# A change to a kernel

A Trainium2 kernel in Tile for eight cores. Each change is traced through the code before it is run; then its result is given, and at the end why.

## The inputs

From the reference program:

~~~python
kernel_name = 'mk_cond_seq_d1_seqx_r2_440f1b'
~~~

The reference program's inputs, by name, type and shape, before any split over the cores:

~~~text
x: bfloat16 [8, 512, 576]
cond_1152: bfloat16 [8, 576]
L0_cond_qkv_w: bfloat16 [576, 1728]
L0_cond_qkv_b: bfloat16 [1728]
L0_cond_out_w: bfloat16 [576, 576]
L0_cond_out_b: bfloat16 [576]
L0_cond_w1: bfloat16 [576, 2304]
L0_cond_b1: bfloat16 [2304]
L0_cond_w2: bfloat16 [2304, 576]
L0_cond_b2: bfloat16 [576]
L0_cond_ada_w: bfloat16 [576, 3456]
L0_cond_ada_b: bfloat16 [3456]
~~~

## The kernel

This version passes the check below.

~~~python
from concourse import bass, mybir
from concourse.masks import make_identity
from concourse.libnrt import PhysicalAddress
from concourse.replica_groups import get_dma_mask_from_physical, logical_to_physical_core_id
BF = mybir.dt.bfloat16
F32 = mybir.dt.float32
ACT = mybir.ActivationFunctionType
ALU = mybir.AluOpType
B, T, D, H, HD, E = 8, 512, 576, 16, 36, 4
F = E * D
EPS = 1e-6
KC = [(112 * i, 112) for i in range(4)] + [(448, 128)]
NT = T // 128
NM = F // 128
def input_shard_spec():
    ax = ("core_a", "core_b", "hbm")
    return {"x": (ax, None, None), "cond_1152": (ax, None)}
def kernel(tc, ins, outs):
    nc = tc.nc
    x, c = ins["x"], ins["cond_1152"]
    qkv_w, qkv_b = ins["L0_cond_qkv_w"], ins["L0_cond_qkv_b"]
    out_w, out_b = ins["L0_cond_out_w"], ins["L0_cond_out_b"]
    w1, b1 = ins["L0_cond_w1"], ins["L0_cond_b1"]
    w2, b2 = ins["L0_cond_w2"], ins["L0_cond_b2"]
    ada_w, ada_b = ins["L0_cond_ada_w"], ins["L0_cond_ada_b"]
    out = outs[0]
    def row_ap(src, offset, dims):
        a = src[:].copy()
        return bass.AP(tensor=a.tensor, offset=a.offset + offset, ap=[list(d) for d in dims])
    with (
        tc.sbuf_pool(name="w", bufs=1) as wp,
        tc.sbuf_pool(name="act", bufs=1) as ap_,
        tc.sbuf_pool(name="p", bufs=2) as pp,
        tc.sbuf_pool(name="tmp", bufs=2) as tp,
        tc.psum_pool(name="ps_s", bufs=2) as pss,
        tc.psum_pool(name="ps_p", bufs=4) as psp,
    ):
        vecs = wp.tile([64, 128], BF, name="vecs")
        nc.vector.memset(vecs[:], 0.0)
        xt = wp.tile([128, NT, D], BF, name="xt")
        ada01 = wp.tile([128, 5, 2 * D], BF, name="ada01")
        ada25 = wp.tile([128, 5, 4 * D], BF, name="ada25", tag="big")
        wqkv = wp.tile([128, 5, 3 * D], BF, name="wqkv", tag="wqkv")
        wo = wp.tile([128, 5, D], BF, name="wo")
        w1s = wp.tile([128, 5, F], BF, name="w1s")
        w2s = wp.tile([128, NM, D], BF, name="w2s")
        bc = wp.tile([128, 4, D], BF, name="bc")
        def load_kc(dst, src, c0, c1, eng, d0=None):
            e0 = c0 if d0 is None else d0
            e1 = e0 + c1 - c0
            eng.dma_start(out=dst[:112, 0:4, e0:e1], in_=src[0:448, c0:c1].rearrange("(k p) c -> p k c", p=112))
            eng.dma_start(out=dst[:, 4, e0:e1], in_=src[448:576, c0:c1])
        nc.sync.dma_start(out=xt[:], in_=x[0].rearrange("(p t) d -> p t d", t=NT))
        nc.scalar.dma_start(out=vecs[54:59, :], in_=row_ap(c, 0, [(112, 5), (1, 128)]))
        nc.scalar.dma_start(out=vecs[0:5, :], in_=row_ap(qkv_b, 0, [(108, 5), (1, 128)]))
        nc.scalar.dma_start(out=vecs[5:10, :], in_=row_ap(qkv_b, D, [(108, 5), (1, 128)]))
        nc.scalar.dma_start(out=vecs[10:11, :], in_=row_ap(qkv_b, 540, [(D, 1), (D, 2), (1, 64)]))
        nc.scalar.dma_start(out=vecs[11:16, :], in_=row_ap(qkv_b, 2 * D, [(112, 5), (1, 128)]))
        nc.scalar.dma_start(out=vecs[16:34, :], in_=row_ap(b1, 0, [(128, NM), (1, 128)]))
        for n, m in enumerate((0, 1, 3, 4)):
            nc.scalar.dma_start(out=vecs[34 + 5 * n : 39 + 5 * n, :], in_=row_ap(ada_b, m * D, [(112, 5), (1, 128)]))
        load_kc(ada01, ada_w, 0, 2 * D, nc.sync)
        for j in range(3):
            load_kc(wqkv, qkv_w, j * D, (j + 1) * D, nc.sync)
        load_kc(ada25, ada_w, 2 * D, 6 * D, nc.sync, 0)
        load_kc(wo, out_w, 0, D, nc.sync)
        for n, (src, o) in enumerate(((ada_b, 2 * D), (ada_b, 5 * D), (out_b, 0), (b2, 0))):
            nc.sync.dma_start(out=bc[:, n, :], in_=row_ap(src, o, [(0, 128), (1, D)]))
        load_kc(w1s, w1, 0, F, nc.sync)
        nc.sync.dma_start(out=w2s[:], in_=w2[:, :].rearrange("(k p) c -> p k c", p=128))
        identf = wp.tile([128, 128], F32, name="identf")
        make_identity(nc, identf[:])
        ident = wp.tile([128, 128], BF, name="ident")
        nc.vector.tensor_copy(ident[:], identf[:])
        mask = wp.tile([128, 3], F32, name="mask")
        for g in range(3):
            nc.vector.reduce_sum(mask[:, g : g + 1], identf[:, 36 * g : 36 * g + 36], axis=mybir.AxisListType.X)
        epsb = wp.tile([128, 1], F32, name="epsb")
        nc.vector.memset(epsb[:], EPS)
        nc.scalar.preload_act_table_set("natural_log_exp_and_others")
        vT_ps = psp.tile([128, 64], BF, name="vT_ps", tag="p")
        nc.tensor.transpose(vT_ps[:], vecs[:], ident[:64, :64])
        vT = wp.tile([128, 64], F32, name="vT")
        nc.vector.tensor_copy(vT[:], vT_ps[:])
        cT = vT[:, 54:59]
        sig = wp.tile([128, 5], F32, name="sig")
        nc.scalar.activation(sig[:], cT, ACT.Exp, scale=-1.0)
        nc.vector.tensor_scalar_add(sig[:], sig[:], 1.0)
        nc.vector.reciprocal(sig[:], sig[:])
        sc = wp.tile([128, 5], BF, name="sc")
        nc.vector.tensor_mul(sc[:], sig[:], cT)
        scb = wp.tile([128, 5, 128], BF, name="scb")
        nc.vector.tensor_copy(scb[:], sc[:].unsqueeze(2).broadcast_to([128, 5, 128]))
        def mods_col(name, pair, vrow):
            ps = psp.tile([128, 10], F32, name=name + "_ps", tag="p")
            first = True
            for kk, (k0, kn) in enumerate(KC):
                for n, m in enumerate(pair):
                    for ci, (c0, _) in enumerate(KC):
                        src = ada01 if m < 2 else ada25
                        col = (m if m < 2 else m - 2) * D + c0
                        nc.tensor.matmul(
                            ps[:, n * 5 + ci : n * 5 + ci + 1],
                            src[:kn, kk, col : col + 128],
                            sc[:kn, kk : kk + 1],
                            start=first,
                            stop=kk == 4,
                            skip_group_check=True,
                        )
                        first = False
            r = wp.tile([128, 10], F32, name=name)
            nc.vector.tensor_add(r[:], ps[:], vT[:, vrow : vrow + 10])
            nc.vector.tensor_scalar_add(r[:, 5:10], r[:, 5:10], 1.0)
            return r
        def mods_bc(name, m, brow):
            r = wp.tile([128, D], F32, name=name)
            for hf in range(2):
                ps = psp.tile([128, 288], F32, name=name + "_ps", tag="p")
                for kk, (k0, kn) in enumerate(KC):
                    col = (m - 2) * D + hf * 288
                    nc.tensor.matmul(ps[:], scb[:kn, kk, :], ada25[:kn, kk, col : col + 288], start=kk == 0, stop=kk == 4)
                nc.vector.tensor_add(r[:, hf * 288 : hf * 288 + 288], ps[:], bc[:, brow, hf * 288 : hf * 288 + 288])
            return r
        m01 = mods_col("m01", (0, 1), 34)
        def layer_norm(src, t, name):
            st = tp.tile([128, 2, 6], F32, name=name + "_st")
            for hf in range(2):
                nc.vector.bn_stats(st[:, hf, :], src[:, hf * 288 : hf * 288 + 288])
            mv = tp.tile([128, 2], F32, name=name + "_mv")
            nc.vector.bn_aggr(mv[:], st[:])
            lv = tp.tile([128, 1], F32, name=name + "_lv")
            nc.scalar.activation(lv[:], mv[:, 1:2], ACT.Ln, bias=epsb[:])
            rs = tp.tile([128, 1], F32, name=name + "_rs")
            nc.scalar.activation(rs[:], lv[:], ACT.Exp, scale=-0.5)
            xn = ap_.tile([128, D], BF, name=f"{name}_xn{t}", tag=f"xn{t}")
            nc.vector.tensor_scalar(xn[:], src, mv[:, 0:1], rs[:], ALU.subtract, ALU.mult)
            return xn
        def to_dT(xns, dst, evac):
            for kk, (k0, kn) in enumerate(KC):
                ps = psp.tile([128, T], BF, name="tps", tag="p")
                for t in range(NT):
                    nc.tensor.transpose(ps[:kn, t * 128 : t * 128 + 128], xns[t][:, k0 : k0 + kn], ident[:])
                evac(kk, kn, dst[:kn, kk, :], ps[:kn, :])
        xns = [layer_norm(xt[:, t, :], t, "ln1") for t in range(NT)]
        yT = ap_.tile([128, 5, T], BF, name="yT", tag="yT")
        def evac1(kk, kn, dst, ps):
            nc.vector.tensor_scalar(dst, ps, m01[:kn, 5 + kk : 6 + kk], m01[:kn, kk : kk + 1], ALU.mult, ALU.add)
        to_dT(xns, yT, evac1)
        qT = ap_.tile([128, 6, T], BF, name="qT", tag="qT")
        kTm = ap_.tile([128, H, T], BF, name="kTm", tag="kTm")
        nc.gpsimd.memset(kTm[:, 15, :], 0.0)
        V = ap_.tile([128, NT, H, HD + 1], BF, name="V", tag="V")
        nc.gpsimd.memset(V[:, :, :, HD : HD + 1], 1.0)
        w16 = wp.tile([128, 5, 128], BF, name="w16")
        nc.gpsimd.memset(w16[:], 0.0)
        for n in range(2):
            nc.gpsimd.tensor_copy(w16[:112, 0:4, 64 * n : 64 * n + 36], wqkv[:112, 0:4, n * D + 540 : n * D + 576])
            nc.gpsimd.tensor_copy(w16[:, 4, 64 * n : 64 * n + 36], wqkv[:, 4, n * D + 540 : n * D + 576])
        def proj(lhs_of):
            ps = psp.tile([128, T], F32, name="proj", tag="p")
            for kk, (k0, kn) in enumerate(KC):
                nc.tensor.matmul(ps[:], lhs_of(kk, kn), yT[:kn, kk, :], start=kk == 0, stop=kk == 4)
            return ps
        def qk_tile(i):
            if i < 5:
                ps = proj(lambda kk, kn: wqkv[:kn, kk, 108 * i : 108 * i + 128])
                nc.vector.tensor_scalar_add(qT[:, i, :], ps[:], vT[:, i : i + 1])
                ps = proj(lambda kk, kn: wqkv[:kn, kk, D + 108 * i : D + 108 * i + 128])
                kf = tp.tile([128, T], BF, name="kf")
                nc.vector.tensor_scalar_add(kf[:], ps[:], vT[:, 5 + i : 6 + i])
                for g in range(3):
                    nc.gpsimd.tensor_scalar_mul(kTm[:, 3 * i + g, :], kf[:], mask[:, g : g + 1])
            else:
                ps = proj(lambda kk, kn: w16[:kn, kk, :])
                nc.vector.tensor_scalar_add(qT[:, 5, :], ps[:], vT[:, 10:11])
                nc.vector.tensor_scalar_add(kTm[0:36, 15, :], ps[64:100, :], vT[64:100, 10:11])
        def v_tile(t):
            for hf in range(2):
                ps = psp.tile([128, 288], F32, name="vps", tag="p")
                for kk, (k0, kn) in enumerate(KC):
                    c0 = 2 * D + hf * 288
                    nc.tensor.matmul(ps[:], yT[:kn, kk, t * 128 : t * 128 + 128], wqkv[:kn, kk, c0 : c0 + 288], start=kk == 0, stop=kk == 4)
                nc.vector.tensor_copy(V[:, t, 8 * hf : 8 * hf + 8, 0:HD], ps[:].rearrange("p (h d) -> p h d", d=HD))
        attn = ap_.tile([128, NT, H, HD], BF, name="attn")
        def scores(u):
            P = pp.tile([128, NT, 2, T], BF, name="P")
            for kt in range(NT):
                s = pss.tile([128, 2, T], F32, name="s")
                for hh in range(2):
                    h = 2 * u + hh
                    nc.tensor.matmul(s[:, hh, :], kTm[:, h, kt * 128 : kt * 128 + 128], qT[:, h // 3, :], start=True, stop=True)
                nc.scalar.activation(P[:, kt], s[:], ACT.Exp, scale=1.0 / 6.0)
            return P
        def pv(u, P):
            o = psp.tile([128, NT, 2, HD + 1], F32, name="o", tag="p")
            for hh in range(2):
                for qt in range(NT):
                    for kt in range(NT):
                        nc.tensor.matmul(o[:, qt, hh, :], P[:, kt, hh, qt * 128 : qt * 128 + 128], V[:, kt, 2 * u + hh, :], start=kt == 0, stop=kt == 3)
            rz = tp.tile([128, NT, 2, 1], F32, name="rz")
            nc.vector.reciprocal(rz[:], o[:, :, :, HD : HD + 1])
            nc.vector.tensor_mul(attn[:, :, 2 * u : 2 * u + 2, :], o[:, :, :, 0:HD], rz[:].broadcast_to([128, NT, 2, HD]))
        qk_tile(0)
        Ps = {0: scores(0)}
        for t in range(NT):
            v_tile(t)
        need = {1: 1, 3: 2, 4: 3, 6: 4, 7: 5}
        m2 = m34 = m5 = None
        for u in range(1, 8):
            if u in need:
                qk_tile(need[u])
            Ps[u] = scores(u)
            pv(u - 1, Ps.pop(u - 1))
            if u == 4:
                m34 = mods_col("m34", (3, 4), 44)
            if u == 5:
                m2 = mods_bc("m2", 2, 0)
            if u == 6:
                m5 = mods_bc("m5", 5, 1)
        pv(7, Ps.pop(7))
        xb = ap_.tile([128, NT, D], F32, name="xb")
        bo2 = wp.tile([128, D], F32, name="bo2")
        nc.gpsimd.tensor_mul(bo2[:], m2[:], bc[:, 2, :])
        b2m = wp.tile([128, D], F32, name="b2m")
        nc.gpsimd.tensor_mul(b2m[:], m5[:], bc[:, 3, :])
        for t in range(NT):
            nc.gpsimd.tensor_add(xb[:, t, :], xt[:, t, :], bo2[:])
        aT = ap_.tile([128, 5, T], BF, name="aT", tag="qT")
        atn = attn[:].rearrange("p t h d -> p t (h d)")
        def evac2(kk, kn, dst, ps):
            nc.vector.tensor_scalar_add(dst, ps, vT[:kn, 11 + kk : 12 + kk])
        to_dT([atn[:, t, :] for t in range(NT)], aT, evac2)
        x2 = ap_.tile([128, NT, D], F32, name="x2")
        xn2 = []
        for t in range(NT):
            for hf in range(2):
                ps = psp.tile([128, 288], F32, name="ops", tag="p")
                sl = slice(hf * 288, hf * 288 + 288)
                for kk, (k0, kn) in enumerate(KC):
                    nc.tensor.matmul(ps[:], aT[:kn, kk, t * 128 : t * 128 + 128], wo[:kn, kk, sl], start=kk == 0, stop=kk == 4)
                nc.vector.tensor_mul(x2[:, t, sl], ps[:], m2[:, sl])
            nc.vector.tensor_add(x2[:, t, :], x2[:, t, :], xb[:, t, :])
            xn2.append(layer_norm(x2[:, t, :], t, "ln2"))
            nc.gpsimd.tensor_add(xb[:, t, :], x2[:, t, :], b2m[:])
        y2T = ap_.tile([128, 5, T], BF, name="y2T", tag="yT")
        def evac3(kk, kn, dst, ps):
            nc.vector.tensor_scalar(dst, ps, m34[:kn, 5 + kk : 6 + kk], m34[:kn, kk : kk + 1], ALU.mult, ALU.add)
        to_dT(xn2, y2T, evac3)
        hT = wp.tile([128, NM, T], BF, name="hT", tag="big")
        for mt in range(NM):
            ps = psp.tile([128, T], F32, name="hps", tag="p")
            for kk, (k0, kn) in enumerate(KC):
                nc.tensor.matmul(ps[:], w1s[:kn, kk, mt * 128 : mt * 128 + 128], y2T[:kn, kk, :], start=kk == 0, stop=kk == 4)
            nc.scalar.activation(hT[:, mt, :], ps[:], ACT.Gelu_apprx_tanh, bias=vT[:, 16 + mt : 17 + mt])
        fin = ap_.tile([128, NT, D], BF, name="fin", tag="V")
        rA = wp.tile([128, 2, 7, D], BF, name="rA", tag="wqkv")
        rB = ap_.tile([128, 2, 7, D], BF, name="rB", tag="kTm")
        nc.gpsimd.memset(rA[:], 0.0)
        nc.gpsimd.memset(rB[:], 0.0)
        recv = [rA[:, 0], rA[:, 1], rB[:, 0], rB[:, 1]]
        for t in range(NT):
            f = tp.tile([128, D], F32, name="f")
            for hf in range(2):
                sl = slice(hf * 288, hf * 288 + 288)
                ps = psp.tile([128, 288], F32, name="fps", tag="p")
                for mt in range(NM):
                    nc.tensor.matmul(ps[:], hT[:, mt, t * 128 : t * 128 + 128], w2s[:, mt, sl], start=mt == 0, stop=mt == NM - 1)
                nc.vector.tensor_mul(f[:, sl], ps[:], m5[:, sl])
            nc.vector.tensor_add(fin[:, t, :], f[:], xb[:, t, :])
        ov = out.rearrange("b (p t) d -> b p t d", t=NT)
        nc.sync.dma_start(out=ov[0], in_=fin[:])
        with tc.collective(replica_groups=[list(range(8))], shared_outs=[rA[:], rB[:]], sems=NT) as cc:
            for arm in tc.SwitchCoreId([mybir.EngineType.Pool], n=128):
                r = arm.logical % 8
                tgt = PhysicalAddress.from_phys(logical_to_physical_core_id(arm.logical - r), arm.pa.node_id)
                if r:
                    mask_ = get_dma_mask_from_physical(arm.pa.phys, tgt.phys)
                    for t in range(NT):
                        cc.remote_dma(recv[t][:, r - 1, :], fin[:, t, :], remote_sem=cc.sems[t], pid=tgt.pnc, routing_id=tgt.rid, dma_engine_mask=mask_)
                else:
                    cc.wait_entry_barrier(synchronizes=[])
                    for t in range(NT):
                        n = 0
                        for s in range(1, 8):
                            sp = logical_to_physical_core_id(arm.logical + s)
                            n += bin(get_dma_mask_from_physical(sp, arm.pa.phys)).count("1")
                        cc.wait_inc(cc.sems[t], n, acquire=[recv[t]])
        for t in range(NT):
            nc.sync.dma_start(out=ov[1:8, :, t, :].rearrange("b p d -> p b d"), in_=recv[t])
~~~

## The check

Each version is built for the chip and then run in the instruction-level simulator with its race detector on. The run must end, and the outputs must be finite and agree with the reference within bounds. A version can fail by a data race, a semaphore race, a deadlock, NaN or inf, wrong values, a read of memory that it has not written, or a refusal by the build. The simulator fills memory that was never written with NaN and refuses most reads of bytes that still belong to an earlier tile. Tile gives a tile its slot at its first write; tiles of one tag take their slots in the order in which the code first writes them, while other ready work may be reordered; a deadlock over slots is found when the kernel is built. The race detector takes semaphore waits and drains, with what follows from them, as order. Queue order serves between TensorE's matmuls and transposes, except in the row-tile case below; on another engine it does not order a compute instruction's write after an earlier compute instruction's read, whatever the distance. It also counts as data races, when nothing orders them, two engines on one PSUM bank and 32-partition quadrant, reads included; two matmuls from different row tiles of one tiling mode into one bank and quadrant; and two Pool instructions in which different Q7 cores both read or both write the same 16 partitions, the cores being counted from each operand's start partition. A wait on an engine's compute instruction covers its earlier compute instructions. Most reads of SBUF or PSUM bytes last written under another tensor's name are refused, padding included.

## Change 1, to the kernel above

~~~diff
--- before.py
+++ after.py
@@ -4,6 +4,8 @@
 from concourse.replica_groups import get_dma_mask_from_physical, logical_to_physical_core_id
 BF = mybir.dt.bfloat16
 F32 = mybir.dt.float32
+I32 = mybir.dt.int32
+AX = mybir.AxisListType.X
 ACT = mybir.ActivationFunctionType
 ALU = mybir.AluOpType
 B, T, D, H, HD, E = 8, 512, 576, 16, 36, 4
@@ -12,6 +14,7 @@
 KC = [(112 * i, 112) for i in range(4)] + [(448, 128)]
 NT = T // 128
 NM = F // 128
+LIMIT = 70.0 * 6.0
 def input_shard_spec():
     ax = ("core_a", "core_b", "hbm")
     return {"x": (ax, None, None), "cond_1152": (ax, None)}
@@ -30,12 +33,12 @@
     with (
         tc.sbuf_pool(name="w", bufs=1) as wp,
         tc.sbuf_pool(name="act", bufs=1) as ap_,
-        tc.sbuf_pool(name="p", bufs=2) as pp,
+        tc.sbuf_pool(name="p", bufs=3) as pp,
         tc.sbuf_pool(name="tmp", bufs=2) as tp,
         tc.psum_pool(name="ps_s", bufs=2) as pss,
         tc.psum_pool(name="ps_p", bufs=4) as psp,
     ):
-        vecs = wp.tile([64, 128], BF, name="vecs")
+        vecs = wp.tile([96, 128], BF, name="vecs")
         nc.vector.memset(vecs[:], 0.0)
         xt = wp.tile([128, NT, D], BF, name="xt")
         ada01 = wp.tile([128, 5, 2 * D], BF, name="ada01")
@@ -51,38 +54,40 @@
             eng.dma_start(out=dst[:112, 0:4, e0:e1], in_=src[0:448, c0:c1].rearrange("(k p) c -> p k c", p=112))
             eng.dma_start(out=dst[:, 4, e0:e1], in_=src[448:576, c0:c1])
         nc.sync.dma_start(out=xt[:], in_=x[0].rearrange("(p t) d -> p t d", t=NT))
-        nc.scalar.dma_start(out=vecs[54:59, :], in_=row_ap(c, 0, [(112, 5), (1, 128)]))
-        nc.scalar.dma_start(out=vecs[0:5, :], in_=row_ap(qkv_b, 0, [(108, 5), (1, 128)]))
-        nc.scalar.dma_start(out=vecs[5:10, :], in_=row_ap(qkv_b, D, [(108, 5), (1, 128)]))
-        nc.scalar.dma_start(out=vecs[10:11, :], in_=row_ap(qkv_b, 540, [(D, 1), (D, 2), (1, 64)]))
-        nc.scalar.dma_start(out=vecs[11:16, :], in_=row_ap(qkv_b, 2 * D, [(112, 5), (1, 128)]))
-        nc.scalar.dma_start(out=vecs[16:34, :], in_=row_ap(b1, 0, [(128, NM), (1, 128)]))
-        for n, m in enumerate((0, 1, 3, 4)):
-            nc.scalar.dma_start(out=vecs[34 + 5 * n : 39 + 5 * n, :], in_=row_ap(ada_b, m * D, [(112, 5), (1, 128)]))
+        nc.scalar.dma_start(out=vecs[64:69, :], in_=row_ap(c, 0, [(112, 5), (1, 128)]))
+        nc.scalar.dma_start(out=vecs[34:64, :], in_=row_ap(ada_b, 0, [(D, 6), (112, 5), (1, 128)]))
         load_kc(ada01, ada_w, 0, 2 * D, nc.sync)
+        nc.scalar.dma_start(out=vecs[0:10, 0:108], in_=row_ap(qkv_b, 0, [(D, 2), (108, 5), (1, 108)]))
+        for n in range(2):
+            nc.gpsimd.dma_start(out=vecs[10:11, 64 * n : 64 * n + 36], in_=row_ap(qkv_b, n * D + 540, [(36, 1), (1, 36)]))
+        nc.gpsimd.dma_start(out=vecs[11:16, :], in_=row_ap(qkv_b, 2 * D, [(112, 5), (1, 128)]))
+        nc.gpsimd.dma_start(out=vecs[16:34, :], in_=row_ap(b1, 0, [(128, NM), (1, 128)]))
         for j in range(3):
             load_kc(wqkv, qkv_w, j * D, (j + 1) * D, nc.sync)
         load_kc(ada25, ada_w, 2 * D, 6 * D, nc.sync, 0)
-        load_kc(wo, out_w, 0, D, nc.sync)
         for n, (src, o) in enumerate(((ada_b, 2 * D), (ada_b, 5 * D), (out_b, 0), (b2, 0))):
             nc.sync.dma_start(out=bc[:, n, :], in_=row_ap(src, o, [(0, 128), (1, D)]))
+        load_kc(wo, out_w, 0, D, nc.sync)
+        nc.sync.dma_start(out=w2s[:], in_=w2[:, :].rearrange("(k p) c -> p k c", p=128))
         load_kc(w1s, w1, 0, F, nc.sync)
-        nc.sync.dma_start(out=w2s[:], in_=w2[:, :].rearrange("(k p) c -> p k c", p=128))
         identf = wp.tile([128, 128], F32, name="identf")
         make_identity(nc, identf[:])
         ident = wp.tile([128, 128], BF, name="ident")
         nc.vector.tensor_copy(ident[:], identf[:])
-        mask = wp.tile([128, 3], F32, name="mask")
+        mask = wp.tile([128, 4], F32, name="mask")
         for g in range(3):
-            nc.vector.reduce_sum(mask[:, g : g + 1], identf[:, 36 * g : 36 * g + 36], axis=mybir.AxisListType.X)
-        epsb = wp.tile([128, 1], F32, name="epsb")
-        nc.vector.memset(epsb[:], EPS)
+            nc.vector.reduce_sum(mask[:, g : g + 1], identf[:, 36 * g : 36 * g + 36], axis=AX)
+        nc.vector.reduce_sum(mask[:, 3:4], identf[:, 0:108], axis=AX)
+        ones = wp.tile([128, 1], F32, name="ones")
+        nc.gpsimd.memset(ones[:], 1.0)
+        nhalf = wp.tile([128, 1], F32, name="nhalf")
+        nc.gpsimd.memset(nhalf[:], -0.5)
         nc.scalar.preload_act_table_set("natural_log_exp_and_others")
-        vT_ps = psp.tile([128, 64], BF, name="vT_ps", tag="p")
-        nc.tensor.transpose(vT_ps[:], vecs[:], ident[:64, :64])
-        vT = wp.tile([128, 64], F32, name="vT")
+        vT_ps = psp.tile([128, 96], BF, name="vT_ps", tag="p")
+        nc.tensor.transpose(vT_ps[:], vecs[:], ident[:96, :96])
+        vT = wp.tile([128, 96], F32, name="vT")
         nc.vector.tensor_copy(vT[:], vT_ps[:])
-        cT = vT[:, 54:59]
+        cT = vT[:, 64:69]
         sig = wp.tile([128, 5], F32, name="sig")
         nc.scalar.activation(sig[:], cT, ACT.Exp, scale=-1.0)
         nc.vector.tensor_scalar_add(sig[:], sig[:], 1.0)
@@ -91,7 +96,7 @@
         nc.vector.tensor_mul(sc[:], sig[:], cT)
         scb = wp.tile([128, 5, 128], BF, name="scb")
         nc.vector.tensor_copy(scb[:], sc[:].unsqueeze(2).broadcast_to([128, 5, 128]))
-        def mods_col(name, pair, vrow):
+        def mods_col(name, pair):
             ps = psp.tile([128, 10], F32, name=name + "_ps", tag="p")
             first = True
             for kk, (k0, kn) in enumerate(KC):
@@ -109,6 +114,7 @@
                         )
                         first = False
             r = wp.tile([128, 10], F32, name=name)
+            vrow = 34 + 5 * pair[0]
             nc.vector.tensor_add(r[:], ps[:], vT[:, vrow : vrow + 10])
             nc.vector.tensor_scalar_add(r[:, 5:10], r[:, 5:10], 1.0)
             return r
@@ -121,36 +127,43 @@
                     nc.tensor.matmul(ps[:], scb[:kn, kk, :], ada25[:kn, kk, col : col + 288], start=kk == 0, stop=kk == 4)
                 nc.vector.tensor_add(r[:, hf * 288 : hf * 288 + 288], ps[:], bc[:, brow, hf * 288 : hf * 288 + 288])
             return r
-        m01 = mods_col("m01", (0, 1), 34)
+        m01 = mods_col("m01", (0, 1))
         def layer_norm(src, t, name):
             st = tp.tile([128, 2, 6], F32, name=name + "_st")
             for hf in range(2):
                 nc.vector.bn_stats(st[:, hf, :], src[:, hf * 288 : hf * 288 + 288])
             mv = tp.tile([128, 2], F32, name=name + "_mv")
             nc.vector.bn_aggr(mv[:], st[:])
-            lv = tp.tile([128, 1], F32, name=name + "_lv")
-            nc.scalar.activation(lv[:], mv[:, 1:2], ACT.Ln, bias=epsb[:])
             rs = tp.tile([128, 1], F32, name=name + "_rs")
-            nc.scalar.activation(rs[:], lv[:], ACT.Exp, scale=-0.5)
+            nc.gpsimd.tensor_scalar_add(rs[:], mv[:, 1:2], EPS)
+            nc.gpsimd.tensor_tensor(rs[:], rs[:], nhalf[:], ALU.pow)
             xn = ap_.tile([128, D], BF, name=f"{name}_xn{t}", tag=f"xn{t}")
             nc.vector.tensor_scalar(xn[:], src, mv[:, 0:1], rs[:], ALU.subtract, ALU.mult)
             return xn
-        def to_dT(xns, dst, evac):
+        def affine(eng, dst, src, mul, add):
+            if eng == 0:
+                nc.vector.tensor_scalar(dst, src, mul, add, ALU.mult, ALU.add)
+            else:
+                nc.scalar.activation(dst, src, ACT.Identity, bias=add, scale=mul)
+        def to_dT(xns, dst, t0, evac):
+            w = 128 * len(xns)
             for kk, (k0, kn) in enumerate(KC):
-                ps = psp.tile([128, T], BF, name="tps", tag="p")
-                for t in range(NT):
-                    nc.tensor.transpose(ps[:kn, t * 128 : t * 128 + 128], xns[t][:, k0 : k0 + kn], ident[:])
-                evac(kk, kn, dst[:kn, kk, :], ps[:kn, :])
+                ps = psp.tile([128, w], BF, name="tps", tag="p")
+                for t, xn in enumerate(xns):
+                    nc.tensor.transpose(ps[:kn, t * 128 : t * 128 + 128], xn[:, k0 : k0 + kn], ident[:])
+                evac(kk, kn, dst[:kn, kk, t0 * 128 : t0 * 128 + w], ps[:kn, :])
         xns = [layer_norm(xt[:, t, :], t, "ln1") for t in range(NT)]
         yT = ap_.tile([128, 5, T], BF, name="yT", tag="yT")
-        def evac1(kk, kn, dst, ps):
-            nc.vector.tensor_scalar(dst, ps, m01[:kn, 5 + kk : 6 + kk], m01[:kn, kk : kk + 1], ALU.mult, ALU.add)
-        to_dT(xns, yT, evac1)
+        to_dT(xns, yT, 0, lambda kk, kn, dst, ps: affine(kk % 2, dst, ps, m01[:kn, 5 + kk : 6 + kk], m01[:kn, kk : kk + 1]))
         qT = ap_.tile([128, 6, T], BF, name="qT", tag="qT")
         kTm = ap_.tile([128, H, T], BF, name="kTm", tag="kTm")
         nc.gpsimd.memset(kTm[:, 15, :], 0.0)
+        nc.gpsimd.tensor_scalar_add(kTm[:, 15, :], kTm[:, 15, :], identf[:, 108:109])
         V = ap_.tile([128, NT, H, HD + 1], BF, name="V", tag="V")
         nc.gpsimd.memset(V[:, :, :, HD : HD + 1], 1.0)
+        qam = wp.tile([128, 6], F32, name="qam")
+        kam = wp.tile([128, 6], F32, name="kam")
+        nc.vector.memset(kam[:], 0.0)
         w16 = wp.tile([128, 5, 128], BF, name="w16")
         nc.gpsimd.memset(w16[:], 0.0)
         for n in range(2):
@@ -161,114 +174,155 @@
             for kk, (k0, kn) in enumerate(KC):
                 nc.tensor.matmul(ps[:], lhs_of(kk, kn), yT[:kn, kk, :], start=kk == 0, stop=kk == 4)
             return ps
+        def absmax(dst, src):
+            nc.vector.tensor_reduce(dst, src, AX, ALU.max, apply_absolute_value=True)
         def qk_tile(i):
             if i < 5:
                 ps = proj(lambda kk, kn: wqkv[:kn, kk, 108 * i : 108 * i + 128])
-                nc.vector.tensor_scalar_add(qT[:, i, :], ps[:], vT[:, i : i + 1])
+                nc.scalar.activation(qT[:, i, :], ps[:], ACT.Identity, bias=vT[:, i : i + 1], scale=mask[:, 3:4])
+                absmax(qam[:, i : i + 1], qT[:, i, :])
                 ps = proj(lambda kk, kn: wqkv[:kn, kk, D + 108 * i : D + 108 * i + 128])
                 kf = tp.tile([128, T], BF, name="kf")
-                nc.vector.tensor_scalar_add(kf[:], ps[:], vT[:, 5 + i : 6 + i])
+                nc.scalar.activation(kf[:], ps[:], ACT.Identity, bias=vT[:, 5 + i : 6 + i])
                 for g in range(3):
-                    nc.gpsimd.tensor_scalar_mul(kTm[:, 3 * i + g, :], kf[:], mask[:, g : g + 1])
+                    nc.vector.tensor_scalar(kTm[:, 3 * i + g, :], kf[:], mask[:, g : g + 1], identf[:, 108 + g : 109 + g], ALU.mult, ALU.add)
+                absmax(kam[:, i : i + 1], kf[:])
             else:
                 ps = proj(lambda kk, kn: w16[:kn, kk, :])
-                nc.vector.tensor_scalar_add(qT[:, 5, :], ps[:], vT[:, 10:11])
+                nc.scalar.activation(qT[:, 5, :], ps[:], ACT.Identity, bias=vT[:, 10:11])
+                absmax(qam[:, 5:6], qT[:, 5, :])
                 nc.vector.tensor_scalar_add(kTm[0:36, 15, :], ps[64:100, :], vT[64:100, 10:11])
+                absmax(kam[0:36, 5:6], kTm[0:36, 15, :])
         def v_tile(t):
             for hf in range(2):
                 ps = psp.tile([128, 288], F32, name="vps", tag="p")
                 for kk, (k0, kn) in enumerate(KC):
                     c0 = 2 * D + hf * 288
                     nc.tensor.matmul(ps[:], yT[:kn, kk, t * 128 : t * 128 + 128], wqkv[:kn, kk, c0 : c0 + 288], start=kk == 0, stop=kk == 4)
-                nc.vector.tensor_copy(V[:, t, 8 * hf : 8 * hf + 8, 0:HD], ps[:].rearrange("p (h d) -> p h d", d=HD))
+                nc.scalar.copy(V[:, t, 8 * hf : 8 * hf + 8, 0:HD], ps[:].rearrange("p (h d) -> p h d", d=HD))
+        for i in (0, 1, 2, 3, 5, 4):
+            qk_tile(i)
+        qk = wp.tile([128, 6], F32, name="qk")
+        nc.vector.tensor_mul(qk[:], qam[:], kam[:])
+        qkm = wp.tile([128, 3, 6], F32, name="qkm")
+        for g in range(3):
+            nc.vector.tensor_scalar_mul(qkm[:, g, :], qk[:], mask[:, g : g + 1])
+        bound_ps = psp.tile([1, 18], F32, name="bound_ps", tag="p")
+        nc.tensor.matmul(bound_ps[:], ones[:], qkm[:].rearrange("p g i -> p (g i)"), start=True, stop=True)
+        bound = wp.tile([1, 1], F32, name="bound")
+        nc.vector.reduce_max(bound[:], bound_ps[:], axis=AX)
+        safe = wp.tile([1, 1], I32, name="safe")
+        nc.vector.tensor_scalar(safe[:], bound[:], LIMIT, None, ALU.is_le)
+        for t in range(NT):
+            v_tile(t)
+        m2 = mods_bc("m2", 2, 0)
+        safe_r = nc.values_load(
+            safe[:], engines=[mybir.EngineType.PE, mybir.EngineType.DVE], min_val=0, max_val=1,
+            skip_runtime_bounds_check_because="a comparison gives 0 or 1",
+        )
+        with tc.If(safe_r < 1):
+            mx = tp.tile([128, 128], BF, name="mx")
+            nc.vector.memset(mx[:], 0.0)
+            for i in range(6):
+                for qt in range(NT):
+                    sl = slice(qt * 128, qt * 128 + 128)
+                    for g in range(3 if i < 5 else 1):
+                        ps = psp.tile([128, T], F32, name="srow", tag="p")
+                        nc.tensor.matmul(ps[:], qT[:, i, sl], kTm[:, 3 * i + g, :], start=True, stop=True)
+                        nc.vector.tensor_reduce(mx[:, 108 + g : 109 + g], ps[:], AX, ALU.max, negate=True)
+                    mps = psp.tile([128, 128], BF, name="mps", tag="p")
+                    nc.tensor.transpose(mps[:], mx[:], ident[:])
+                    nc.vector.tensor_add(qT[:, i, sl], qT[:, i, sl], mps[:])
+        xb = ap_.tile([128, NT, D], F32, name="xb")
+        bo2 = wp.tile([128, D], F32, name="bo2")
+        for kk, (k0, kn) in enumerate(KC):
+            nc.gpsimd.tensor_mul(wo[:kn, kk, :], wo[:kn, kk, :], m2[:kn, :])
+        nc.gpsimd.tensor_mul(bo2[:], m2[:], bc[:, 2, :])
+        for t in range(NT):
+            nc.gpsimd.tensor_add(xb[:, t, :], xt[:, t, :], bo2[:])
         attn = ap_.tile([128, NT, H, HD], BF, name="attn")
-        def scores(u):
-            P = pp.tile([128, NT, 2, T], BF, name="P")
-            for kt in range(NT):
-                s = pss.tile([128, 2, T], F32, name="s")
+        atn = attn[:].rearrange("p t h d -> p t (h d)")
+        x2 = ap_.tile([128, NT, D], F32, name="x2")
+        aT = ap_.tile([128, 5, T], BF, name="aT")
+        y2T = ap_.tile([128, 5, T], BF, name="y2T", tag="yT")
+        def scores(u, half):
+            P = pp.tile([128, 2, 2, 2, 256], BF, name="P")
+            for kp in range(2):
+                s = pss.tile([128, 2, 2, 256], F32, name="s")
                 for hh in range(2):
                     h = 2 * u + hh
-                    nc.tensor.matmul(s[:, hh, :], kTm[:, h, kt * 128 : kt * 128 + 128], qT[:, h // 3, :], start=True, stop=True)
-                nc.scalar.activation(P[:, kt], s[:], ACT.Exp, scale=1.0 / 6.0)
+                    for k2 in range(2):
+                        kt = 2 * kp + k2
+                        nc.tensor.matmul(s[:, hh, k2, :], kTm[:, h, kt * 128 : kt * 128 + 128], qT[:, h // 3, half * 256 : half * 256 + 256], start=True, stop=True)
+                nc.scalar.activation(P[:, kp], s[:], ACT.Exp, scale=1.0 / 6.0)
             return P
-        def pv(u, P):
-            o = psp.tile([128, NT, 2, HD + 1], F32, name="o", tag="p")
+        def pv(u, half, P):
+            o = psp.tile([128, 2, 2, HD + 1], F32, name="o", tag="p")
             for hh in range(2):
-                for qt in range(NT):
+                for qt in range(2):
                     for kt in range(NT):
-                        nc.tensor.matmul(o[:, qt, hh, :], P[:, kt, hh, qt * 128 : qt * 128 + 128], V[:, kt, 2 * u + hh, :], start=kt == 0, stop=kt == 3)
-            rz = tp.tile([128, NT, 2, 1], F32, name="rz")
+                        nc.tensor.matmul(o[:, qt, hh, :], P[:, kt // 2, hh, kt % 2, qt * 128 : qt * 128 + 128], V[:, kt, 2 * u + hh, :], start=kt == 0, stop=kt == 3)
+            rz = tp.tile([128, 2, 2, 1], F32, name="rz")
             nc.vector.reciprocal(rz[:], o[:, :, :, HD : HD + 1])
-            nc.vector.tensor_mul(attn[:, :, 2 * u : 2 * u + 2, :], o[:, :, :, 0:HD], rz[:].broadcast_to([128, NT, 2, HD]))
-        qk_tile(0)
-        Ps = {0: scores(0)}
+            nc.vector.tensor_mul(attn[:, 2 * half : 2 * half + 2, 2 * u : 2 * u + 2, :], o[:, :, :, 0:HD], rz[:].broadcast_to([128, 2, 2, HD]))
+        def out_proj(half):
+            ts = [2 * half, 2 * half + 1]
+            to_dT([atn[:, t, :] for t in ts], aT, ts[0], lambda kk, kn, dst, ps: nc.vector.tensor_scalar_add(dst, ps, vT[:kn, 11 + kk : 12 + kk]))
+            xn2 = []
+            for t in ts:
+                for hf in range(2):
+                    ps = psp.tile([128, 288], F32, name="ops", tag="p")
+                    sl = slice(hf * 288, hf * 288 + 288)
+                    for kk, (k0, kn) in enumerate(KC):
+                        nc.tensor.matmul(ps[:], aT[:kn, kk, t * 128 : t * 128 + 128], wo[:kn, kk, sl], start=kk == 0, stop=kk == 4)
+                    nc.vector.tensor_add(x2[:, t, sl], ps[:], xb[:, t, sl])
+                xn2.append(layer_norm(x2[:, t, :], t, "ln2"))
+            to_dT(xn2, y2T, ts[0], lambda kk, kn, dst, ps: affine(0, dst, ps, m34[:kn, 5 + kk : 6 + kk], m34[:kn, kk : kk + 1]))
+        pend = None
+        for half in range(2):
+            for u in range(8):
+                P = scores(u, half)
+                if pend is not None:
+                    pv(*pend)
+                pend = (u, half, P)
+                if half == 0 and u == 2:
+                    m5 = mods_bc("m5", 5, 1)
+                    b2m = wp.tile([128, D], F32, name="b2m")
+                    nc.gpsimd.tensor_mul(b2m[:], m5[:], bc[:, 3, :])
+                    for mt in range(NM):
+                        nc.gpsimd.tensor_mul(w2s[:, mt, :], w2s[:, mt, :], m5[:])
+                if half == 0 and u == 5:
+                    m34 = mods_col("m34", (3, 4))
+                if half == 1 and u == 1:
+                    out_proj(0)
+        pv(*pend)
+        out_proj(1)
         for t in range(NT):
-            v_tile(t)
-        need = {1: 1, 3: 2, 4: 3, 6: 4, 7: 5}
-        m2 = m34 = m5 = None
-        for u in range(1, 8):
-            if u in need:
-                qk_tile(need[u])
-            Ps[u] = scores(u)
-            pv(u - 1, Ps.pop(u - 1))
-            if u == 4:
-                m34 = mods_col("m34", (3, 4), 44)
-            if u == 5:
-                m2 = mods_bc("m2", 2, 0)
-            if u == 6:
-                m5 = mods_bc("m5", 5, 1)
-        pv(7, Ps.pop(7))
-        xb = ap_.tile([128, NT, D], F32, name="xb")
-        bo2 = wp.tile([128, D], F32, name="bo2")
-        nc.gpsimd.tensor_mul(bo2[:], m2[:], bc[:, 2, :])
-        b2m = wp.tile([128, D], F32, name="b2m")
-        nc.gpsimd.tensor_mul(b2m[:], m5[:], bc[:, 3, :])
-        for t in range(NT):
-            nc.gpsimd.tensor_add(xb[:, t, :], xt[:, t, :], bo2[:])
-        aT = ap_.tile([128, 5, T], BF, name="aT", tag="qT")
-        atn = attn[:].rearrange("p t h d -> p t (h d)")
-        def evac2(kk, kn, dst, ps):
-            nc.vector.tensor_scalar_add(dst, ps, vT[:kn, 11 + kk : 12 + kk])
-        to_dT([atn[:, t, :] for t in range(NT)], aT, evac2)
-        x2 = ap_.tile([128, NT, D], F32, name="x2")
-        xn2 = []
-        for t in range(NT):
-            for hf in range(2):
-                ps = psp.tile([128, 288], F32, name="ops", tag="p")
-                sl = slice(hf * 288, hf * 288 + 288)
-                for kk, (k0, kn) in enumerate(KC):
-                    nc.tensor.matmul(ps[:], aT[:kn, kk, t * 128 : t * 128 + 128], wo[:kn, kk, sl], start=kk == 0, stop=kk == 4)
-                nc.vector.tensor_mul(x2[:, t, sl], ps[:], m2[:, sl])
-            nc.vector.tensor_add(x2[:, t, :], x2[:, t, :], xb[:, t, :])
-            xn2.append(layer_norm(x2[:, t, :], t, "ln2"))
             nc.gpsimd.tensor_add(xb[:, t, :], x2[:, t, :], b2m[:])
-        y2T = ap_.tile([128, 5, T], BF, name="y2T", tag="yT")
-        def evac3(kk, kn, dst, ps):
-            nc.vector.tensor_scalar(dst, ps, m34[:kn, 5 + kk : 6 + kk], m34[:kn, kk : kk + 1], ALU.mult, ALU.add)
-        to_dT(xn2, y2T, evac3)
         hT = wp.tile([128, NM, T], BF, name="hT", tag="big")
-        for mt in range(NM):
-            ps = psp.tile([128, T], F32, name="hps", tag="p")
-            for kk, (k0, kn) in enumerate(KC):
-                nc.tensor.matmul(ps[:], w1s[:kn, kk, mt * 128 : mt * 128 + 128], y2T[:kn, kk, :], start=kk == 0, stop=kk == 4)
-            nc.scalar.activation(hT[:, mt, :], ps[:], ACT.Gelu_apprx_tanh, bias=vT[:, 16 + mt : 17 + mt])
         fin = ap_.tile([128, NT, D], BF, name="fin", tag="V")
         rA = wp.tile([128, 2, 7, D], BF, name="rA", tag="wqkv")
         rB = ap_.tile([128, 2, 7, D], BF, name="rB", tag="kTm")
-        nc.gpsimd.memset(rA[:], 0.0)
-        nc.gpsimd.memset(rB[:], 0.0)
         recv = [rA[:, 0], rA[:, 1], rB[:, 0], rB[:, 1]]
-        for t in range(NT):
-            f = tp.tile([128, D], F32, name="f")
-            for hf in range(2):
-                sl = slice(hf * 288, hf * 288 + 288)
-                ps = psp.tile([128, 288], F32, name="fps", tag="p")
-                for mt in range(NM):
-                    nc.tensor.matmul(ps[:], hT[:, mt, t * 128 : t * 128 + 128], w2s[:, mt, sl], start=mt == 0, stop=mt == NM - 1)
-                nc.vector.tensor_mul(f[:, sl], ps[:], m5[:, sl])
-            nc.vector.tensor_add(fin[:, t, :], f[:], xb[:, t, :])
+        def ffn(half):
+            cs = slice(half * 256, half * 256 + 256)
+            for m2_ in range(NM // 2):
+                ps = psp.tile([128, 2, 256], F32, name="hps", tag="p")
+                for j in range(2):
+                    mt = 2 * m2_ + j
+                    for kk, (k0, kn) in enumerate(KC):
+                        nc.tensor.matmul(ps[:, j, :], w1s[:kn, kk, mt * 128 : mt * 128 + 128], y2T[:kn, kk, cs], start=kk == 0, stop=kk == 4)
+                    nc.scalar.activation(hT[:, mt, cs], ps[:, j, :], ACT.Gelu_apprx_tanh, bias=vT[:, 16 + mt : 17 + mt])
+            for t in (2 * half, 2 * half + 1):
+                for hf in range(2):
+                    sl = slice(hf * 288, hf * 288 + 288)
+                    ps = psp.tile([128, 288], F32, name="fps", tag="p")
+                    for mt in range(NM):
+                        nc.tensor.matmul(ps[:], hT[:, mt, t * 128 : t * 128 + 128], w2s[:, mt, sl], start=mt == 0, stop=mt == NM - 1)
+                    nc.vector.tensor_add(fin[:, t, sl], ps[:], xb[:, t, sl])
+        ffn(0)
+        ffn(1)
         ov = out.rearrange("b (p t) d -> b p t d", t=NT)
-        nc.sync.dma_start(out=ov[0], in_=fin[:])
         with tc.collective(replica_groups=[list(range(8))], shared_outs=[rA[:], rB[:]], sems=NT) as cc:
             for arm in tc.SwitchCoreId([mybir.EngineType.Pool], n=128):
                 r = arm.logical % 8
@@ -286,4 +340,5 @@
                             n += bin(get_dma_mask_from_physical(sp, arm.pa.phys)).count("1")
                         cc.wait_inc(cc.sems[t], n, acquire=[recv[t]])
         for t in range(NT):
+            nc.sync.dma_start(out=ov[0, :, t, :], in_=fin[:, t, :])
             nc.sync.dma_start(out=ov[1:8, :, t, :].rearrange("b p d -> p b d"), in_=recv[t])
~~~

### Trace

1. The diff in order.
 - Names: `I32`, `AX` and `LIMIT` are added; pool `p` goes to 3 buffers.
 - `vecs` grows to 96 rows. c moves to rows 64:69, all six ada_b groups go to 34:64, and q/k bias rows are cut to 108 columns.
 - Load order changes for bc, wo, w2s and w1s.
 - `mask` gets a fourth column, `ones` and `nhalf` are new, `epsb` goes.
 - `mods_col` derives its row. `layer_norm` uses Pool add and pow. `affine` is added and `to_dT` takes halves.
 - `kTm` gains one-rows at 108+g. `qam`, `kam`, `qk`, `qkm`, `bound` and `safe` are new.
 - A runtime `tc.If` block shifts qT.
 - wo and w2s are scaled in place; attention, projection and ffn are split in halves.
 - `aT` leaves tag qT. The memsets of `rA` and `rB` are removed. The store of fin moves to the end.

2. Bias rows. ada_b: dims (D,6),(112,5),(1,128) give 30 rows for 34:64, and the last element is 5*576+448+127=3455, inside 3456. `mods_col` (0,1) starts at 34; (3,4) starts at 34+15=49 and takes 49..58, which are groups 3 and 4. c is at 64..68 and cT reads 64:69. Row 10 is filled in columns 0:36 and 64:100, and the rest is zero from `nc.vector.memset(vecs[:], 0.0)`. The transpose is [96,128] into [128,96] with `ident[:96, :96]`, so shapes agree. Source and destination dims differ in form, but 30*128 elements are on both sides, as the former row-10 load did with [1,2,64] into [1,128].

3. Is qT zero at partitions 108..127, where kTm now has ones? For i<5 the output is ps*mask[:,3]+vT. The mask is 0 there, and vT is 0 since columns 108: of rows 0:10 were never loaded. For i=5, w16 has zero columns 100..127, and the bias is zero. The product with a one-row adds nothing on the normal path. kTm head 15 is zeroed, gets row 108, then rows 0:36. Projection columns end at 108*4+128=560 of 576, so nothing unwritten is read.

4. Bound. qam column i is written over 128 partitions; kam is zeroed first and column 5 gets rows 0:36. qkm is [128,3,6], flattened to 18, and `bound_ps` is [1,18] with `ones` [128,1]. The per-head sum of max|q|max|k| is an upper bound of the raw score, and 70*6 keeps the Exp argument at or below 70, finite in fp32 and bf16. safe is 0 or 1.

5. The `If` body. Its engines are TensorE and VectorE, the same two given to `values_load`. mx columns 108+g get the negated row maximum, the transpose puts them on rows 108+g, and qT is added with one PSUM input. Do stale columns 109, 110 at i=5 matter? kTm head 15 has only row 108 set, so they meet zeros. The result is right in either branch.

6. PSUM. s is [2,2,256] fp32 = 4 KiB = 2 banks, times 2 = 4 banks, and tag p takes 4, total 8. In s, hh=0 has one bank with k2=0 and k2=1 each start=True. The second start clears bits, not data, and neither accumulates further, which the Trainium skill's PSUM page supports. In `hps` both j share one bank: gelu of j=0 reads while the matmuls of j=1 would write. These are one tile, and Tile serializes same-bank access of two engines within a tensor. o takes 2*2*37*4=592 bytes, and its groups run one after another.

7. Attention indexes. u=0, half=0: kt=0..3 maps to kp=kt//2, k2=kt%2, and pv reads `P[:, kt // 2, hh, kt % 2, ...]`, the same mapping. half=1 reads qT columns 256:512 and writes attn t=2,3. `out_proj(0)` comes at half=1, u=1: by then pv(7,0) was issued at half=1, u=0, so attn t=0,1 is complete. m34 exists from half 0, u=5. The last trip leaves pend=(7,1), flushed before `out_proj(1)`. At most two P tiles are live, in three slots.

8. Folding. wo[k,c]*m2[c] plus xb = x + m2*out_b gives the same sum. w2s*m5 and b2m match the former result, apart from bf16 rounding. xb is updated for all t after out_proj(1), before ffn. m5, m34 and m2 read ada25 before hT takes tag big. y2T takes yT's slot at out_proj(0), after all projections.

9. layer_norm. Pool works on [128,1] SBUF operands, each core on its own 16 partitions, so the add then pow on rs stays within a core. nhalf is -0.5. Whether pow is taken by the builder on Pool is not something the Trainium skill says; no printed line contradicts it.

10. Space, bytes per partition. Pool w: 256+4608+11520+23040+17280+5760+23040+20736+4608 = 110848; identities, scb, w16 3328; m2, m5, bo2, b2m 9216; small tiles about 1000. Pool act: 4608+5120+6144+16384+4736+4608+9216+5120+9216 = 65152. p 12288; tmp about 3200. About 205000 against about 212,800, so it fits with over 7 KB left.

11. Removed memsets. Earlier `nc.gpsimd.memset(rA[:], 0.0)` and the one for rB wrote every byte on every core under those names. Who writes rA and rB now? Only `cc.remote_dma(recv[t][:, r - 1, :], ...)`, aimed at the core with r=0. There s=1..7 fill indexes 0..6 of each recv[t], so all 7*576 elements of four buffers are written, and `wait_inc` holds the root until they land.

12. Cores with r=1..7. Their arm sends only; nothing arrives in their own rA or rB. After the switch, outside any arm, the loop runs on every core: `nc.sync.dma_start(out=ov[1:8, :, t, :]..., in_=recv[t])`. At t=0 on core 1 the source is rA[:, 0], which occupies tag wqkv's slot. Its bytes were last written by the loads of `wqkv`. At t=2 it is rB, over kTm's bytes. Does some line close this? `shared_outs=[rA[:], rB[:]]` declares the buffers but moves no data into a sender. No other write is printed. The read is therefore of bytes still held under wqkv's name, on seven cores out of eight, on every schedule.

13. Store of fin at the end: it reads fin[:, t, :], written by both hf halves. On the root, fin is stored to ov[0] as before, so nothing is lost there.

14. Weighing. The arithmetic, banks, slots and the conditional block hold. What remains is the build's view of Pool pow, which is open, and the stale receive buffers, which are met deterministically at the first output copy of `recv[t]` on a sending core. The forecast is a refused read of bytes that still belong to another tile.

Verdict before the run: it reads memory that it has not written, or goes out of bounds (chance of passing: 9 in 100).

### Result

The version read memory that it had not written, or went out of bounds.

~~~text
concourse.bass_interp.WorkerFailure: Worker process crashed during simulation: 8 (exit code 1)
Worker 8 raised RuntimeError: Attempt to read data for sbuf tensor rA_1597 (id: 118) accessed memory that's potentially conflicting with
- wqkv_117 (line 46, id: 10)
~~~

## Trying a fix

Steps 11 and 12 found this: worker 8's read of `rA_1597` (id 118) meets `wqkv_117` (line 46, id 10) because the two memsets were removed. A repair must write both buffers on every core; restoring both also mends `rB` over `kTm`.

~~~diff
--- before.py
+++ after.py
@@ -304,4 +304,6 @@
         rA = wp.tile([128, 2, 7, D], BF, name="rA", tag="wqkv")
         rB = ap_.tile([128, 2, 7, D], BF, name="rB", tag="kTm")
+        nc.gpsimd.memset(rA[:], 0.0)
+        nc.gpsimd.memset(rB[:], 0.0)
         recv = [rA[:, 0], rA[:, 1], rB[:, 0], rB[:, 1]]
         def ffn(half):
~~~

Each memset covers its whole tile, so all four `recv` slices hold bytes under their own names on senders too. The first writes wait for the last projections and scores, which do not depend on the receive buffers, so no slot cycle arises and no space is added. On the root they precede the collective, as in the passing kernel. The remaining risk is a race or value fault elsewhere that the crash hid. Chance of passing: 88 in 100.

The patched version passed the check.

The pass confirms that writing both buffers on every core ends the refused read; the patched version was not run on a chip. This cures the fault and gives up the change's removal of the two memsets, so Pool writes both buffers again. "A repair must write both buffers on every core" is too strong: issuing the `recv[t]` stores on the root alone would also end the read. The rest of the change stays.

## Why change 1 failed

The deciding rule, that most reads of bytes last written under another tensor's name are refused, comes from the check's text. Before the change, the Pool memsets of both buffers gave every core a write under the buffers' own names ahead of the store loop, on senders as well as on the root.

On a chip a sender would copy old `wqkv` bytes into its own `ov[1:8]`. The senders send only `fin`, so the root's result likely does not depend on them. No chip run shows this.

The trace in hindsight. The forecast was right, by the true cause: steps 11 and 12 decided it. Step 11 has one false phrase: "`wait_inc` holds the root until they land". It executes nothing; later accesses of `recv[t]` wait for the count. The byte sums of step 10 recount to 110848, 3328, 9216 and 65152 as written. Step 9 left Pool `pow` open. The patched version keeps that line and passes, so build and simulator accept it; the same pass covers the bank sharing of step 6, in the simulator only. It shows that the conditional block of step 5 builds; nothing printed shows that its body ran, so the result of that branch rests on the trace. The trace named no second fault, and the pass showed none.

To carry over. When a change removes the memset of a receive buffer, check each core that still reads it after the role switch, and find who wrote those bytes there under that name, the senders' own copies included.
